# A change to a kernel

A Trainium2 kernel in raw Bass for eight cores. Each change is traced through the code before it is run; then its result is given, and at the end why.

## The inputs

From the reference program:

~~~python
kernel_name = 'mk_prb_d1_jaxref_4096_d99dc6'
def setup_inputs(seed: int = 0):
    np.random.seed(seed)
    _w = jnp.asarray
    def _L0_attn_setup():
        import jax, jax.numpy as jnp
        import numpy as np
        import math
        NUM_HEADS = 32
        HEAD_DIM = 128
        HIDDEN = NUM_HEADS * HEAD_DIM
        BATCH = 2
        SEQ = 2048
        def _alibi_slopes(n_heads):
            closest_pow2 = 2 ** math.floor(math.log2(n_heads))
            base = 2.0 ** (-2.0 ** (-(math.log2(closest_pow2) - 3)))
            slopes = [base ** i for i in range(1, closest_pow2 + 1)]
            if closest_pow2 != n_heads:
                extra_base = 2.0 ** (-2.0 ** (-(math.log2(2 * closest_pow2) - 3)))
                n_extra = min(closest_pow2, n_heads - closest_pow2)
                slopes += [extra_base ** i for i in range(1, 2 * n_extra + 1, 2)]
            return jnp.asarray(slopes, dtype=jnp.float32)
        key = jax.random.key(seed)
        k1, k2, k3, k4 = jax.random.split(key, 4)
        hidden_states = jax.random.normal(k1, (BATCH, SEQ, HIDDEN), dtype=jnp.float32)
        Wq = jax.random.normal(k2, (HIDDEN, HIDDEN), dtype=jnp.float32) * 0.02
        Wkv = jax.random.normal(k3, (HIDDEN, 2 * HEAD_DIM), dtype=jnp.float32) * 0.02
        Wo = jax.random.normal(k4, (HIDDEN, HIDDEN), dtype=jnp.float32) * 0.02
        return {'hidden_states': hidden_states, 'Wq': Wq, 'Wkv': Wkv, 'Wo': Wo}
    _L0_attn_in = _L0_attn_setup()
    def _L0_ffn_setup():
        import jax, jax.numpy as jnp
        import numpy as np
        BLOCK = 32
        key = jax.random.key(seed)
        k1, k2, k3 = jax.random.split(key, 3)
        B, S, I, O = (2, 2048, 4096, 4096)
        A = jax.random.normal(k1, (B, S, I), dtype=jnp.float32)
        w_q = jax.random.randint(k2, (O, I), 0, 255, dtype=jnp.int32)
        scales = jax.random.uniform(k3, (O, I // BLOCK), dtype=jnp.float32) * 0.05
        return {'A': A, 'w_q': w_q, 'scales': scales}
    _L0_ffn_in = _L0_ffn_setup()
    _d = {
        "L0_attn_hidden_states": _L0_attn_in["hidden_states"],
        "L0_attn_Wq": _L0_attn_in["Wq"],
        "L0_attn_Wkv": _L0_attn_in["Wkv"],
        "L0_attn_Wo": _L0_attn_in["Wo"],
        "L0_ffn_w_q": _L0_ffn_in["w_q"],
        "L0_ffn_scales": _L0_ffn_in["scales"],
    }
    _x0 = _d["L0_attn_hidden_states"]
    _d["L0_attn_hidden_states"] = jax.random.normal(jax.random.fold_in(jax.random.key(seed), 1), (4, 2048, 4096), dtype=_x0.dtype)
    del _x0
    return _d
~~~

## The kernel

This version passes the check below.

~~~python
import math
from contextlib import ExitStack
import numpy as np
import ml_dtypes
import concourse.bass as bass
import concourse.mybir as mybir
from concourse.bass_utils import run_bass_kernel_spmd
F32 = mybir.dt.float32
BF16 = mybir.dt.bfloat16
I32 = mybir.dt.int32
AF = mybir.ActivationFunctionType
ALU = mybir.AluOpType
B, S, D = 4, 2048, 4096
NH, HD = 32, 128
NT = 16
NOB = D // 128
ATT_SCALE = 1.0 / math.sqrt(HD)
BIG = 3.0e38
def _alibi_slopes(n_heads):
    cp2 = 2 ** math.floor(math.log2(n_heads))
    base = 2.0 ** (-2.0 ** (-(math.log2(cp2) - 3)))
    slopes = [base ** i for i in range(1, cp2 + 1)]
    if cp2 != n_heads:
        eb = 2.0 ** (-2.0 ** (-(math.log2(2 * cp2) - 3)))
        ne = min(cp2, n_heads - cp2)
        slopes += [eb ** i for i in range(1, 2 * ne + 1, 2)]
    return slopes
SLOPES = [float(s) for s in _alibi_slopes(NH)]
def pos_of(j):
    return 3 - j if j < 4 else j
def j_at(p):
    return 3 - p if p < 4 else p
def key_slot(t):
    return 2 * j_at(t) if t < 8 else 2 * (t - 8) + 1
def load_blocks(half):
    return [2 * j_at(p) + half for p in range(8)] + [2 * i + 1 - half for i in range(8)]
ORDER = [7, 0, 6, 1, 5, 2, 4, 3]
ITEMS = [(h, j) for h in range(NH) for j in ORDER]
NI = len(ITEMS)
LAG = 4
NORM = 2
def chunks_of(j):
    n = 256 * (j + 1)
    return [(0, n)] if n <= 1024 else [(0, 1024), (1024, n)]
def groups_of(j):
    n = 2 * j + 2
    return [(0, n)] if n <= 8 else [(0, n // 2), (n // 2, n)]
CH0, GR0 = [0], [0]
for _h, _j in ITEMS:
    CH0.append(CH0[-1] + len(chunks_of(_j)))
    GR0.append(GR0[-1] + len(groups_of(_j)))
NCH, NGR = CH0[NI], GR0[NI]
Q_FILL = {4: [(0, 0)], 6: [(1, 0)], 8: [(0, 1)], 9: [(1, 1)], 10: [(2, 0)], 11: [(2, 1)],
          12: [(3, 0)], 13: [(3, 1)], 15: [(4, 0)], 16: [(4, 1)]}
NH1 = 5
QG = []
for _t in range(NT + 1):
    QG += Q_FILL.get(_t, [])
NQ1 = len(QG)
QG += [(h, qc) for h in range(NH1, NH) for qc in range(2)]
QIDX = {g: i for i, g in enumerate(QG)}
PAIR = 9
QSTEPS = (len(QG) - NQ1) // 2 * PAIR
def q_done(h):
    return max(QIDX[(h, 0)], QIDX[(h, 1)]) + 1
def q_upto(g):
    if g < 0:
        return 0
    p, r = g // PAIR, g % PAIR + 1
    return min((len(QG) - NQ1) * 32, 64 * p + (r * 8 if r <= 4 else 32 + (r - 4) * 32 // 5))
FF0 = QSTEPS + 4
NSTEP = NI + LAG + 1
def f_upto(g):
    if g < NI:
        return max(0, (g + 1 - FF0) * 32 // (NI - FF0))
    return 32 + (g + 1 - NI) * 32 // (NSTEP - NI)
def build_rel(half):
    out = np.zeros((128, 2048), dtype=np.float64)
    qi = np.arange(128)[:, None]
    for s in range(16):
        off = (s // 2 * 2 + half if s % 2 == 0 else s // 2 * 2 + 1 - half) * 128
        k = off + np.arange(128)[None, :] - (14 + half) * 128 - qi
        out[:, s * 128:(s + 1) * 128] = np.where(k <= 0, k, -1e30)
    return out.astype(np.float32)
BASE = 16512
O_XNT = BASE
O_QAT = O_XNT + 65536
O_KT = O_QAT + 65536
O_VT = O_KT + 4096
O_WQ = O_VT + 4096
O_R = O_WQ + 16384
O_SB = O_R + 8192
O_PB = O_SB + 12288
O_PT = O_PB + 12288
O_SM = O_PT + 18432
def build_nc():
    nc = bass.Bass("TRN2", target_bir_lowering=False)
    x_d = nc.dram_tensor("x", [S, D], F32, kind="ExternalInput").ap()
    xT_d = nc.dram_tensor("xT", [D, 1024], F32, kind="ExternalInput").ap()
    wq_d = nc.dram_tensor("wq", [NH, 128, 32 * 128], F32, kind="ExternalInput").ap()
    wkv_d = nc.dram_tensor("wkv", [128, 32 * 256], F32, kind="ExternalInput").ap()
    wo_d = nc.dram_tensor("wo", [NOB, 128, 32 * 128], F32, kind="ExternalInput").ap()
    wqi_d = nc.dram_tensor("wqi", [NOB, 128, 32 * 128], I32, kind="ExternalInput").ap()
    scales_d = nc.dram_tensor("scales", [128, D], F32, kind="ExternalInput").ap()
    ident_d = nc.dram_tensor("ident", [128, 128], F32, kind="ExternalInput").ap()
    rel_d = nc.dram_tensor("rel", [128, 2048], F32, kind="ExternalInput").ap()
    out_d = nc.dram_tensor("out", [D, 1024], F32, kind="ExternalOutput").ap()
    at = nc.alloc_sbuf_tensor_at
    xnt = at("xnt", [128, 32 * 1024], BF16, offset=O_XNT)
    qat = at("qat", [128, NH * 1024], BF16, offset=O_QAT)
    kt = at("kt", [128, 2048], BF16, offset=O_KT)
    vt = at("vt", [128, 2048], BF16, offset=O_VT)
    wqs = at("wqs", [128, 2 * D], BF16, offset=O_WQ)
    xblk = at("xblk", [128, 3 * D], F32, offset=O_QAT + 8 * 2048)
    xn_tm = at("xn_tm", [128, 2 * D], BF16, offset=O_R)
    wkvb = at("wkvb", [128, 32 * 256], BF16, offset=O_R + 16384)
    xnto = at("xnto", [128, 2 * D], BF16, offset=O_R + 32768)
    knat = at("knat", [128, 2 * 128], BF16, offset=O_R + 49152)
    rel = at("rel_s", [128, 2048], F32, offset=O_R)
    sb = at("sb", [128, 3072], F32, offset=O_SB)
    pb = at("pb", [128, 2 * 2048 + 2 * 1024], BF16, offset=O_PB)
    pt = at("pt", [128, 18 * 512], BF16, offset=O_PT)
    wit = [at("wit0", [128, D], BF16, offset=O_WQ), at("wit1", [128, D], BF16, offset=O_R),
           at("wit2", [128, D], BF16, offset=O_PB)]
    wot = [at("wot0", [128, D], BF16, offset=O_WQ + 8192), at("wot1", [128, D], BF16, offset=O_SB),
           at("wot2", [128, D], BF16, offset=O_PT), at("wot3", [128, D], BF16, offset=O_PT + 8192)]
    xo = [at("xo0", [128, 1024], F32, offset=O_SB + 8192), at("xo1", [128, 1024], F32, offset=O_PB + 8192),
          at("xo2", [128, 1024], F32, offset=O_KT)]
    ident = at("ident_s", [128, 128], BF16, offset=O_SM)
    sct = at("sct", [128, 3 * 128], F32, offset=O_SM + 256)
    lnst = at("lnst", [128, 2 * 48], F32, offset=O_SM + 1792)
    lnag = at("lnag", [128, 2 * 2], F32, offset=O_SM + 2176)
    lnmv = at("lnmv", [128, 2 * 4], F32, offset=O_SM + 2208)
    mx = at("mx", [128, 4 * 2], F32, offset=O_SM + 2240)
    sm = at("sm", [128, 4], F32, offset=O_SM + 2272)
    rc = at("rc", [128, 4], F32, offset=O_SM + 2304)
    with ExitStack() as stk:
        sem = lambda name: stk.enter_context(nc.semaphore(name))
        ld = [sem(f"ld{i}") for i in range(3)]
        ident_ld = sem("ident_ld")
        wkv_ld = sem("wkv_ld")
        rel_ld = sem("rel_ld")
        sc_ld = [sem(f"sc_ld{i}") for i in range(3)]
        wq_ld = [sem(f"wq_ld{i}") for i in range(2)]
        wo_ld = [sem(f"wo_ld{i}") for i in range(4)]
        wi_ld = [sem(f"wi_ld{i}") for i in range(3)]
        xt_ld = [sem(f"xt_ld{i}") for i in range(3)]
        so = [sem(f"so{i}") for i in range(3)]
        ln_step = sem("ln_step")
        ln_var = sem("ln_var")
        ln_std = sem("ln_std")
        ln_ok = sem("ln_ok")
        xn_ok = sem("xn_ok")
        tr_ok = sem("tr_ok")
        xe_ok = sem("xe_ok")
        kv_ok = sem("kv_ok")
        ke_ok = sem("ke_ok")
        kt_ok = sem("kt_ok")
        kte_ok = sem("kte_ok")
        q_ok = sem("q_ok")
        qa_ok = sem("qa_ok")
        qv_ok = sem("qv_ok")
        sc_ok = sem("sc_ok")
        mx_ok = sem("mx_ok")
        ex_ok = sem("ex_ok")
        rc_ok = sem("rc_ok")
        pn_ok = sem("pn_ok")
        pt_ok = sem("pt_ok")
        pe_ok = sem("pe_ok")
        av_ok = sem("av_ok")
        ao_ok = sem("ao_ok")
        d0_ok = sem("d0_ok")
        dq_ok = sem("dq_ok")
        of_ok = sem("of_ok")
        oo_ok = sem("oo_ok")
        cmb_ok = sem("cmb_ok")
        st1 = ExitStack()
        en = st1.enter_context
        psKV = en(nc.psum_tensor("psKV", [128, 1024], F32))
        psKT = en(nc.psum_tensor("psKT", [128, 1024], BF16))
        en(nc.psum_tensor("ps_pad", [128, 512], F32))
        psT = en(nc.psum_tensor("psT", [128, 2048], BF16))
        psV = en(nc.psum_tensor("psV", [128, 512], F32))
        psQ = en(nc.psum_tensor("psQ", [128, 512], F32))
        st1.close()
        st2 = ExitStack()
        psS = st2.enter_context(nc.psum_tensor("psS", [128, 2048], F32))
        st2.close()
        st3 = ExitStack()
        psE = st3.enter_context(nc.psum_tensor("psE", [128, 4096], F32))
        st3.close()
        def q_bank(i):
            return psV if i < NQ1 and i % 2 == 1 else psQ
        def p_slice(g, n):
            p0 = g // 2 % 2 * 2048 if g % 2 == 0 else 4096 + g // 2 % 2 * 1024
            return pb[:, p0:p0 + n]
        def s_slice(g, a, b):
            s0 = 0 if g % 2 == 0 else 2048
            return sb[:, s0 + a:s0 + b]
        def e_bank(ob, half):
            bank = ((7, 1), (2, 3))[ob % 2][half]
            return psE[:, bank * 512:(bank + 1) * 512]
        def sync_program(e):
            for t in range(NT):
                if t >= 3:
                    e.wait_ge(xn_ok, t - 2)
                s = 2 - t % 3
                e.dma_start(out=xblk[:, s * D:(s + 1) * D], in_=x_d[t * 128:(t + 1) * 128, :]).then_inc(ld[t % 3], 16)
            for ob in range(3):
                e.dma_start(out=sct[:, ob * 128:(ob + 1) * 128],
                            in_=scales_d[:, ob * 128:(ob + 1) * 128]).then_inc(sc_ld[ob], 16)
            e.wait_ge(tr_ok, 4 * 15)
            e.dma_start(out=rel[:], in_=rel_d).then_inc(rel_ld, 16)
            for ob in range(NOB + 1):
                if ob < NOB:
                    if ob >= 3:
                        e.wait_ge(so[ob % 3], 16 * (ob // 3))
                    if ob == 0:
                        e.wait_ge(ex_ok, NI)
                    if ob == 1:
                        e.wait_ge(pt_ok, NGR)
                    if ob == 2:
                        e.wait_ge(sc_ok, NCH)
                    e.dma_start(out=xo[ob % 3][:], in_=xT_d[ob * 128:(ob + 1) * 128, :]).then_inc(xt_ld[ob % 3], 16)
                    if ob + 3 < NOB:
                        if ob == 0:
                            e.wait_ge(d0_ok, 4)
                        else:
                            e.wait_ge(dq_ok, ob)
                        e.dma_start(out=sct[:, (ob % 3) * 128:(ob % 3 + 1) * 128],
                                    in_=scales_d[:, (ob + 3) * 128:(ob + 4) * 128]).then_inc(sc_ld[ob % 3], 16)
                if ob >= 1:
                    o = ob - 1
                    e.wait_ge(cmb_ok, 2 * (o + 1))
                    e.dma_start(out=out_d[o * 128:(o + 1) * 128, :], in_=xo[o % 3][:]).then_inc(so[o % 3], 16)
            for i in range(3):
                e.wait_ge(so[i], 16 * ((NOB - i + 2) // 3))
        def gpsimd_program(e):
            e.dma_start(out=ident[:], in_=ident_d).then_inc(ident_ld, 16)
            e.wait_ge(ld[0], 16)
            e.dma_start(out=wkvb[:], in_=wkv_d).then_inc(wkv_ld, 16)
            e.wait_ge(ld[2], 16)
            for h in range(NH):
                if h >= 2:
                    e.wait_ge(q_ok, q_done(h - 2))
                e.dma_start(out=wqs[:, (h % 2) * D:(h % 2 + 1) * D], in_=wq_d[h]).then_inc(wq_ld[h % 2], 16)
            e.wait_ge(q_ok, q_done(NH - 2))
            e.dma_start(out=wit[0][:], in_=wqi_d[0]).then_inc(wi_ld[0], 16)
            e.wait_ge(q_ok, q_done(NH - 1))
            e.dma_start(out=wot[0][:], in_=wo_d[0]).then_inc(wo_ld[0], 16)
            e.wait_ge(mx_ok, NCH)
            e.dma_start(out=wit[1][:], in_=wqi_d[1]).then_inc(wi_ld[1], 16)
            e.wait_ge(ex_ok, NI)
            e.dma_start(out=wot[1][:], in_=wo_d[1]).then_inc(wo_ld[1], 16)
            e.wait_ge(pt_ok, NGR)
            e.dma_start(out=wit[2][:], in_=wqi_d[2]).then_inc(wi_ld[2], 16)
            e.wait_ge(av_ok, 2 * NH)
            for ob in range(2, 4):
                e.dma_start(out=wot[ob][:], in_=wo_d[ob]).then_inc(wo_ld[ob], 16)
            for ob in range(3, NOB):
                e.wait_ge(of_ok, ob - 2)
                e.dma_start(out=wit[ob % 3][:], in_=wqi_d[ob]).then_inc(wi_ld[ob % 3], 16)
                if ob + 1 < NOB:
                    e.wait_ge(oo_ok, ob - 2)
                    e.dma_start(out=wot[(ob + 1) % 4][:], in_=wo_d[ob + 1]).then_inc(wo_ld[(ob + 1) % 4], 16)
        def vector_program(e):
            def ln_stats(t):
                s, b2 = 2 - t % 3, t % 2
                e.wait_ge(ld[t % 3], 16 * (t // 3 + 1))
                for c in range(8):
                    ins = e.bn_stats(lnst[:, b2 * 48 + c * 6:b2 * 48 + (c + 1) * 6],
                                     xblk[:, s * D + c * 512:s * D + (c + 1) * 512])
                ins.then_inc(ln_step, 1)
                e.wait_ge(ln_step, 3 * t + 1)
                if t >= 2:
                    e.wait_ge(xn_ok, t - 1)
                e.bn_aggr(lnag[:, b2 * 2:(b2 + 1) * 2], lnst[:, b2 * 48:(b2 + 1) * 48]).then_inc(ln_step, 1)
                e.wait_ge(ln_step, 3 * t + 2)
                e.tensor_scalar(lnmv[:, b2 * 4:b2 * 4 + 1], lnag[:, b2 * 2 + 1:b2 * 2 + 2],
                                1e-5, None, ALU.add).then_inc(ln_var, 1)
                e.wait_ge(ln_std, t + 1)
                e.reciprocal(lnmv[:, b2 * 4 + 2:b2 * 4 + 3], lnmv[:, b2 * 4 + 1:b2 * 4 + 2]).then_inc(ln_step, 1)
                e.wait_ge(ln_step, 3 * t + 3)
                e.scalar_tensor_tensor(lnmv[:, b2 * 4 + 3:b2 * 4 + 4], lnag[:, b2 * 2:b2 * 2 + 1], -1.0,
                                       lnmv[:, b2 * 4 + 2:b2 * 4 + 3], ALU.mult, ALU.mult).then_inc(ln_ok, 1)
            def kv_evict(t):
                e.wait_ge(kv_ok, t + 1)
                if t >= 2:
                    e.wait_ge(kt_ok, t - 1)
                k0 = t % 2 * 512
                s = key_slot(t)
                e.tensor_copy(knat[:, t % 2 * 128:(t % 2 + 1) * 128], psKV[:, k0:k0 + 128])
                e.tensor_copy(vt[:, s * 128:(s + 1) * 128], psKV[:, k0 + 128:k0 + 256]).then_inc(ke_ok, 1)
            def kt_evict(t):
                s = key_slot(t)
                e.wait_ge(kt_ok, t + 1)
                e.tensor_copy(kt[:, s * 128:(s + 1) * 128], psKT[:, t % 2 * 128:(t % 2 + 1) * 128]).then_inc(kte_ok, 1)
            ln_stats(0)
            for t in range(NT + 1):
                if t + 1 < NT:
                    ln_stats(t + 1)
                if t >= 2:
                    kt_evict(t - 2)
                if t >= 1:
                    kv_evict(t - 1)
            kt_evict(NT - 1)
            def q_evict(i):
                h, qc = QG[i]
                e.wait_ge(q_ok, i + 1)
                e.tensor_scalar(qat[:, h * 1024 + qc * 512:h * 1024 + (qc + 1) * 512], psQ[:],
                                ATT_SCALE / SLOPES[h], None, ALU.mult).then_inc(qv_ok, 1)
            def row_min(g, k):
                h, j = ITEMS[g]
                c = CH0[g] + k
                a, b = chunks_of(j)[k]
                n = 256 * (j + 1)
                e.wait_ge(sc_ok, c + 1)
                if k == 0 and g >= 2:
                    e.wait_ge(ex_ok, g - 1)
                if c == 0:
                    e.wait_ge(rel_ld, 16)
                if k == 1:
                    e.wait_ge(mx_ok, c)
                prev = BIG if k == 0 else mx[:, g % 4 * 2:g % 4 * 2 + 1]
                e.tensor_tensor_reduce(s_slice(g, a, b), psS[:, c % 2 * 1024:c % 2 * 1024 + b - a],
                                       rel[:, 2048 - n + a:2048 - n + b], -SLOPES[h], prev, ALU.add, ALU.min,
                                       mx[:, g % 4 * 2 + k:g % 4 * 2 + k + 1]).then_inc(mx_ok, 1)
            def row_reciprocal(g):
                e.wait_ge(ex_ok, g + 1)
                e.reciprocal(rc[:, g % 4:g % 4 + 1], sm[:, g % 4:g % 4 + 1]).then_inc(rc_ok, 1)
            def normalise(g):
                n = 256 * (ITEMS[g][1] + 1)
                e.wait_ge(rc_ok, g + 1)
                e.tensor_scalar(p_slice(g, n), p_slice(g, n), rc[:, g % 4:g % 4 + 1], None,
                                ALU.mult).then_inc(pn_ok, 1)
            def av_evict(i):
                h, lo = i // 2, i % 2
                q0 = h * 1024 + (0 if lo else 512)
                e.wait_ge(av_ok, i + 1)
                e.tensor_copy(qat[:, q0:q0 + 512], psV[:]).then_inc(ao_ok, 1)
            def dequant_part(k):
                e.wait_ge(wi_ld[0], 16)
                e.wait_ge(sc_ld[0], 16)
                w = wit[0][:, k * 1024:(k + 1) * 1024].rearrange("p (t c) -> p t c", c=128)
                sc = bass.AP(sct, 0, [[3 * 128, 128], [0, 8], [1, 128]])
                e.scalar_tensor_tensor(w, w, 128.0, sc, ALU.subtract, ALU.mult).then_inc(d0_ok, 1)
            for g in range(NSTEP):
                for i in range(NQ1, len(QG)):
                    if q_upto(g - 2) < (i - NQ1 + 1) * 32 <= q_upto(g - 1):
                        q_evict(i)
                if g < NI:
                    row_min(g, 0)
                if NORM <= g < NI + NORM:
                    row_reciprocal(g - NORM)
                if g < NI and len(chunks_of(ITEMS[g][1])) == 2:
                    row_min(g, 1)
                if NORM <= g < NI + NORM:
                    normalise(g - NORM)
                if g >= 8 and g % 8 == LAG - 1:
                    av_evict(2 * (g // 8 - 1))
                if g >= 8 and g % 8 == LAG:
                    av_evict(2 * (g // 8 - 1) + 1)
                if QSTEPS <= g < QSTEPS + 4:
                    dequant_part(g - QSTEPS)
            def dequant(ob):
                b3 = ob % 3
                e.wait_ge(wi_ld[b3], 16 * (ob // 3 + 1))
                e.wait_ge(sc_ld[b3], 16 * (ob // 3 + 1))
                w = wit[b3][:].rearrange("p (t c) -> p t c", c=128)
                sc = bass.AP(sct, b3 * 128, [[3 * 128, 128], [0, 32], [1, 128]])
                e.scalar_tensor_tensor(w, w, 128.0, sc, ALU.subtract, ALU.mult).then_inc(dq_ok, 1)
            def combine(ob, half):
                xt = xo[ob % 3][:, half * 512:(half + 1) * 512]
                if ob == 0:
                    e.wait_ge(oo_ok, 1)
                else:
                    e.wait_ge(of_ok, ob + 1)
                e.wait_ge(xt_ld[ob % 3], 16 * (ob // 3 + 1))
                e.tensor_tensor(xt, e_bank(ob, half), xt, ALU.add).then_inc(cmb_ok, 1)
            dequant(1)
            for ob in range(NOB):
                if ob + 2 < NOB:
                    dequant(ob + 2)
                combine(ob, 0)
                combine(ob, 1)
        def scalar_program(e):
            def std(t):
                b2 = t % 2
                e.wait_ge(ln_var, t + 1)
                e.activation(lnmv[:, b2 * 4 + 1:b2 * 4 + 2], lnmv[:, b2 * 4:b2 * 4 + 1], AF.Sqrt).then_inc(ln_std, 1)
            def normed(t):
                s, b2 = 2 - t % 3, t % 2
                e.wait_ge(ln_ok, t + 1)
                if t >= 2:
                    e.wait_ge(tr_ok, 4 * (t - 1))
                e.activation(xn_tm[:, b2 * D:(b2 + 1) * D], xblk[:, s * D:(s + 1) * D], AF.Identity,
                             bias=lnmv[:, b2 * 4 + 3:b2 * 4 + 4], scale=lnmv[:, b2 * 4 + 2:b2 * 4 + 3]
                             ).then_inc(xn_ok, 1)
            def q_evict(h, qc):
                i = QIDX[(h, qc)]
                e.wait_ge(q_ok, i + 1)
                e.mul(qat[:, h * 1024 + qc * 512:h * 1024 + (qc + 1) * 512], q_bank(i)[:],
                      ATT_SCALE / SLOPES[h]).then_inc(qa_ok, 1)
            std(0)
            normed(0)
            for t in range(NT + 1):
                if t < NT:
                    if t >= 10:
                        e.wait_ge(kv_ok, t - 1)
                    for gr in range(4):
                        if gr == 3 and t + 1 < NT:
                            std(t + 1)
                        e.wait_ge(tr_ok, t * 4 + gr + 1)
                        if t < 8:
                            dst = bass.AP(xnt, (gr * 8) * 1024 + t * 128, [[32 * 1024, 128], [1024, 8], [1, 128]])
                        else:
                            dst = bass.AP(xnto, t % 2 * D + gr * 1024, [[2 * D, 128], [128, 8], [1, 128]])
                        e.copy(dst, psT[:, gr % 2 * 1024:(gr % 2 + 1) * 1024].rearrange("p (i c) -> p i c", c=128)
                               ).then_inc(xe_ok, 1)
                    if t + 1 < NT:
                        normed(t + 1)
                for h, qc in Q_FILL.get(t, []):
                    q_evict(h, qc)
            def exps(g):
                h, j = ITEMS[g]
                n = 256 * (j + 1)
                k = len(chunks_of(j)) - 1
                e.wait_ge(mx_ok, CH0[g + 1])
                if g >= 4:
                    e.wait_ge(pt_ok, GR0[g - 3])
                e.activation(p_slice(g, n), s_slice(g, 0, n), AF.Exp, bias=mx[:, g % 4 * 2 + k:g % 4 * 2 + k + 1],
                             scale=-1.0, accum_out=sm[:, g % 4:g % 4 + 1]).then_inc(ex_ok, 1)
            def pt_evict(g, k):
                h, j = ITEMS[g]
                i = GR0[g] + k
                a, b = groups_of(j)[k]
                e.wait_ge(pt_ok, i + 1)
                if k == 0 and g % 8 < 2 and h >= 1:
                    e.wait_ge(av_ok, 2 * (h - 1) + 1 + g % 8)
                c0 = a * 512 + (j - 4) * 128 if j >= 4 else (18 - b) * 512 + (3 - j) * 128
                e.copy(bass.AP(pt, c0, [[18 * 512, 128], [512, b - a], [1, 128]]),
                       psT[:, i % 2 * 1024:i % 2 * 1024 + (b - a) * 128].rearrange("p (i c) -> p i c", c=128)
                       ).then_inc(pe_ok, 1)
            for g in range(NI + LAG):
                if g >= LAG:
                    for k in range(len(groups_of(ITEMS[g - LAG][1]))):
                        pt_evict(g - LAG, k)
                if g < NI:
                    exps(g)
        def tensor_program(e):
            def q_matmul(i, dt):
                h, qc = QG[i]
                if dt == 0:
                    e.wait_ge(wq_ld[h % 2], 16 * (h // 2 + 1))
                    if NQ1 > i >= 2:
                        e.wait_ge(qa_ok, i - 1)
                    if i >= NQ1:
                        e.wait_ge(qa_ok, NQ1)
                    if i > NQ1:
                        e.wait_ge(qv_ok, i - NQ1)
                w0 = h % 2 * D + dt * 128
                ins = e.matmul(q_bank(i)[:], wqs[:, w0:w0 + 128],
                               xnt[:, dt * 1024 + qc * 512:dt * 1024 + (qc + 1) * 512],
                               start=(dt == 0), stop=(dt == 31))
                if dt == 31:
                    ins.then_inc(q_ok, 1)
            def x_transposes(t, gr):
                gid = t * 4 + gr
                if gr == 0:
                    e.wait_ge(xn_ok, t + 1)
                if gid == 0:
                    e.wait_ge(ident_ld, 16)
                if gid >= 2:
                    e.wait_ge(xe_ok, gid - 1)
                for i in range(8):
                    x0 = t % 2 * D + (gr * 8 + i) * 128
                    ins = e.transpose(psT[:, gid % 2 * 1024 + i * 128:gid % 2 * 1024 + (i + 1) * 128],
                                      xn_tm[:, x0:x0 + 128], ident[:])
                ins.then_inc(tr_ok, 1)
            def k_transpose(t):
                e.wait_ge(ke_ok, t + 1)
                if t >= 2:
                    e.wait_ge(kte_ok, t - 1)
                e.transpose(psKT[:, t % 2 * 128:(t % 2 + 1) * 128], knat[:, t % 2 * 128:(t % 2 + 1) * 128],
                            ident[:]).then_inc(kt_ok, 1)
            def kv_product(t, d0, d1):
                if d0 == 0:
                    e.wait_ge(xe_ok, 4 * (t + 1))
                    if t == 0:
                        e.wait_ge(wkv_ld, 16)
                    if t >= 2:
                        e.wait_ge(ke_ok, t - 1)
                for dt in range(d0, d1):
                    if t < 8:
                        lhsT = xnt[:, dt * 1024 + t * 128:dt * 1024 + (t + 1) * 128]
                    else:
                        lhsT = xnto[:, t % 2 * D + dt * 128:t % 2 * D + (dt + 1) * 128]
                    ins = e.matmul(psKV[:, t % 2 * 512:t % 2 * 512 + 256], lhsT, wkvb[:, dt * 256:(dt + 1) * 256],
                                   start=(dt == 0), stop=(dt == 31))
                if d1 == 32:
                    ins.then_inc(kv_ok, 1)
            for t in range(NT + 1):
                if t < NT:
                    x_transposes(t, 0)
                    x_transposes(t, 1)
                if t >= 2:
                    k_transpose(t - 2)
                if t >= 1:
                    kv_product(t - 1, 0, 10)
                if t < NT:
                    x_transposes(t, 2)
                if t >= 1:
                    kv_product(t - 1, 10, 20)
                if t < NT:
                    x_transposes(t, 3)
                if t >= 1:
                    kv_product(t - 1, 20, 32)
                for h, qc in Q_FILL.get(t, []):
                    for dt in range(32):
                        if t == NT and dt == 20:
                            k_transpose(NT - 1)
                        q_matmul(QIDX[(h, qc)], dt)
            def scores(g):
                h, j = ITEMS[g]
                p0 = h * 1024 + pos_of(j) * 128
                if g % 8 == 0 and h < NH1:
                    e.wait_ge(qa_ok, q_done(h))
                if g % 8 == 0 and h >= NH1:
                    e.wait_ge(qv_ok, q_done(h) - NQ1)
                if g == 0:
                    e.wait_ge(kte_ok, NT)
                for k, (a, b) in enumerate(chunks_of(j)):
                    c = CH0[g] + k
                    if c >= 2:
                        e.wait_ge(mx_ok, c - 1)
                    for k0 in range(a, b, 512):
                        k1 = min(b, k0 + 512)
                        ins = e.matmul(psS[:, c % 2 * 1024 + k0 - a:c % 2 * 1024 + k1 - a], qat[:, p0:p0 + 128],
                                       kt[:, k0:k1], start=True, stop=True)
                    ins.then_inc(sc_ok, 1)
            def p_transposes(g):
                h, j = ITEMS[g]
                n = 256 * (j + 1)
                e.wait_ge(pn_ok, g + 1)
                for k, (a, b) in enumerate(groups_of(j)):
                    gid = GR0[g] + k
                    if gid >= 2:
                        e.wait_ge(pe_ok, gid - 1)
                    for i in range(b - a):
                        kb = a + i if j >= 4 else b - 1 - i
                        ins = e.transpose(psT[:, gid % 2 * 1024 + i * 128:gid % 2 * 1024 + (i + 1) * 128],
                                          p_slice(g, n)[:, kb * 128:(kb + 1) * 128], ident[:])
                    ins.then_inc(pt_ok, 1)
            def by_v(i):
                h, lo = i // 2, i % 2
                e.wait_ge(pe_ok, GR0[8 * h + 7 + lo])
                if i >= 1:
                    e.wait_ge(ao_ok, i)
                nkb = 8 if lo else 16
                for kb in range(nkb):
                    if lo:
                        w = (4 - kb // 2) * 128
                        rhs, o0 = pt[:, (17 - kb) * 512:(17 - kb) * 512 + w], 0
                    else:
                        o0 = max(0, kb // 2 - 4) * 128
                        rhs, w = pt[:, kb * 512 + o0:(kb + 1) * 512], 512 - o0
                    ins = e.matmul(psV[:, o0:o0 + w], vt[:, kb * 128:(kb + 1) * 128], rhs,
                                   start=(kb == 0), stop=(kb == nkb - 1))
                ins.then_inc(av_ok, 1)
            def f_matmul(ob, dt, half, first, final):
                return e.matmul(e_bank(ob, half), wit[ob % 3][:, dt * 128:(dt + 1) * 128],
                                xnt[:, dt * 1024 + half * 512:dt * 1024 + (half + 1) * 512], start=first, stop=final)
            for g in range(NSTEP):
                if g < NI:
                    scores(g)
                if g >= 8 and g % 8 == LAG - 1:
                    by_v(2 * (g // 8 - 1))
                if g >= 8 and g % 8 == LAG:
                    by_v(2 * (g // 8 - 1) + 1)
                if LAG <= g < NI + LAG:
                    p_transposes(g - LAG)
                for m in range(q_upto(g - 1) if g else 0, q_upto(g)):
                    q_matmul(NQ1 + m // 32, m % 32)
                for m in range(f_upto(g - 1), f_upto(g)):
                    if m == 0:
                        e.wait_ge(d0_ok, 4)
                        e.wait_ge(qv_ok, len(QG) - NQ1)
                    if m == 32:
                        e.wait_ge(mx_ok, NCH)
                    ins = f_matmul(0, m % 32, m // 32, m % 32 == 0, False)
                    if m == 63:
                        ins.then_inc(of_ok, 1)
            for ob in range(NOB):
                e.wait_ge(wo_ld[ob % 4], 16 * (ob // 4 + 1))
                if ob == 0:
                    e.wait_ge(ao_ok, 2 * NH)
                if ob == 1:
                    e.wait_ge(mx_ok, NCH)
                if ob >= 2:
                    e.wait_ge(cmb_ok, 2 * (ob - 1))
                for h in range(NH):
                    for half in range(2):
                        ins = e.matmul(e_bank(ob, half), wot[ob % 4][:, h * 128:(h + 1) * 128],
                                       qat[:, h * 1024 + half * 512:h * 1024 + (half + 1) * 512],
                                       start=(ob > 0 and h == 0), stop=(ob == 0 and h == NH - 1))
                ins.then_inc(oo_ok, 1)
                if ob == 0:
                    continue
                e.wait_ge(dq_ok, ob)
                for dt in range(32):
                    for half in range(2):
                        ins = f_matmul(ob, dt, half, False, dt == 31)
                ins.then_inc(of_ok, 1)
        with nc.Block() as block:
            block.sync(sync_program)
            block.gpsimd(gpsimd_program)
            block.vector(vector_program)
            block.scalar(scalar_program)
            block.tensor(tensor_program)
    mybir.codegen_inst_isa_subclasses(nc)
    return nc
def _feature_order():
    return np.arange(D).reshape(128, 32).T.reshape(-1)
def _tiled(w, cols):
    runs = w.shape[1] // cols
    return np.ascontiguousarray(w.reshape(128, 32, runs, cols).transpose(2, 0, 1, 3)).reshape(runs, 128, 32 * cols)
def kernel(L0_attn_hidden_states, L0_attn_Wq, L0_attn_Wkv, L0_attn_Wo,
           L0_ffn_w_q, L0_ffn_scales):
    x = np.asarray(L0_attn_hidden_states, dtype=np.float32)
    wq = _tiled(np.asarray(L0_attn_Wq, dtype=np.float32), 128)
    wkv = _tiled(np.asarray(L0_attn_Wkv, dtype=np.float32), 256)[0]
    wo = np.asarray(L0_attn_Wo, dtype=np.float32)
    wo = np.ascontiguousarray(wo.reshape(NH, 128, NOB, 128).transpose(2, 1, 0, 3)).reshape(NOB, 128, NH * 128)
    wqi = _tiled(np.asarray(L0_ffn_w_q, dtype=np.int32).T, 128)
    scales = np.ascontiguousarray(np.asarray(L0_ffn_scales, dtype=np.float32).T)
    nc = build_nc()
    in_maps = []
    for c in range(8):
        b, half = c // 2, c % 2
        perm = np.concatenate([np.arange(t * 128, (t + 1) * 128) for t in load_blocks(half)])
        in_maps.append({
            "x": np.ascontiguousarray(x[b][perm][:, _feature_order()]),
            "xT": np.ascontiguousarray(x[b][perm[:1024]].T),
            "wq": wq, "wkv": wkv, "wo": wo, "wqi": wqi, "scales": scales,
            "ident": np.eye(128, dtype=np.float32),
            "rel": build_rel(half),
        })
    res = run_bass_kernel_spmd(nc, in_maps, core_ids=list(range(8)))
    out = np.empty((B, S, D), dtype=np.float32)
    for c in range(8):
        b, half = c // 2, c % 2
        oc = np.asarray(res.results[c]["out"], dtype=np.float32)
        for i, t in enumerate(load_blocks(half)[:8]):
            out[b, t * 128:(t + 1) * 128, :] = oc[:, i * 128:(i + 1) * 128].T
    return out
~~~

## The check

Each version is built for the chip and then run in the instruction-level simulator with its race detector on. The run must end, and the outputs must be finite and agree with the reference within bounds. A version can fail by a data race, a semaphore race, a deadlock, NaN or inf, wrong values, a read of memory that it has not written, or a refusal by the build. The simulator fills memory that was never written with NaN and refuses most reads of bytes that still belong to an earlier tile.

## Change 1, to the kernel above

~~~diff
--- before.py
+++ after.py
@@ -50,16 +50,17 @@
     CH0.append(CH0[-1] + len(chunks_of(_j)))
     GR0.append(GR0[-1] + len(groups_of(_j)))
 NCH, NGR = CH0[NI], GR0[NI]
-Q_FILL = {4: [(0, 0)], 6: [(1, 0)], 8: [(0, 1)], 9: [(1, 1)], 10: [(2, 0)], 11: [(2, 1)],
-          12: [(3, 0)], 13: [(3, 1)], 15: [(4, 0)], 16: [(4, 1)]}
-NH1 = 5
+Q_FILL = {4: [(0, 0)], 5: [(1, 0)], 8: [(0, 1), (1, 1)]}
+for _h in range(2, 10):
+    Q_FILL[_h + 7] = [(_h, 0), (_h, 1)]
+NH1 = 10
 QG = []
 for _t in range(NT + 1):
     QG += Q_FILL.get(_t, [])
 NQ1 = len(QG)
 QG += [(h, qc) for h in range(NH1, NH) for qc in range(2)]
 QIDX = {g: i for i, g in enumerate(QG)}
-PAIR = 9
+PAIR = 11
 QSTEPS = (len(QG) - NQ1) // 2 * PAIR
 def q_done(h):
     return max(QIDX[(h, 0)], QIDX[(h, 1)]) + 1
@@ -67,7 +68,7 @@
     if g < 0:
         return 0
     p, r = g // PAIR, g % PAIR + 1
-    return min((len(QG) - NQ1) * 32, 64 * p + (r * 8 if r <= 4 else 32 + (r - 4) * 32 // 5))
+    return min((len(QG) - NQ1) * 32, 64 * p + (r * 32 // 5 if r <= 5 else 32 + (r - 5) * 32 // 6))
 FF0 = QSTEPS + 4
 NSTEP = NI + LAG + 1
 def f_upto(g):
~~~

### Trace

1. Hunks in order.
 - `Q_FILL` and `NH1 = 10` move heads 0 to 9 (20 groups) into the load phase. This touches banks psQ and psV, `qat` heads 8 and 9 (bytes under `xblk`), `wq_ld`, `q_ok`, `qa_ok`, and every loop that iterates `Q_FILL.get(t, [])`.
 - `PAIR = 11` gives QSTEPS 22·11 = 242 and FF0 246.
 - `q_upto` gets a 5+6 split.

2. Group list: t=4 (0,0); t=5 (1,0); t=8 (0,1),(1,1); t=9..16 both halves of heads 2..9. So NQ1 = 20. `xnt` columns: (0,0) and (1,0) need tokens 0..3, and `kv_product(3)` at t=4 has already waited `xe_ok` 16. At t=8, `kv_product(7)` has waited `xe_ok` 32, so qc=1 is complete.

3. Are the projection banks recycled safely? Group i waits `qa_ok` i-1, so group i-2, the former user of the same bank, has been evicted. At t=16 group 18 waits 17 and group 19 waits 18. The first later group waits `qa_ok` NQ1 = 20. The wait values hold.

4. Are the weight slots safe? q_done(0)=3, q_done(1)=4, q_done(2)=6. The load of h waits q_done(h-2), after both groups of the slot's former head. Head t-7 at iteration t needs only head t-9 finished, so gpsimd does not stall in a cycle.

5. Do heads 8 and 9 overwrite live x data? `xblk` starts at O_QAT + 16384, exactly head 8. Slot 0 spans heads 8..15, and `2 - t % 3` gives slot 0 to t=14 last. Head 8 is evicted by ScalarE after `q_ok`, from matmuls behind `x_transposes(15, 0)`, which waited `xn_ok` 16. Counts 15 and 16 mean normed(14) and normed(15) completed, and normed(14) waited `ln_ok` behind the statistics. The load of t=14 was waited through `ld[2]`. Heads 8 and 9 are clear.

6. Is there a cycle between ScalarE and TensorE? ScalarE iteration t evicts after its transposes' copies and normed(t+1). TensorE iteration t needs only evictions of iteration t-1. VectorE `ln_stats(t+1)` needs std(t+1), which precedes the evictions. No cycle appears.

7. The last trip, t = NT = 16, on TensorE: `for h, qc in Q_FILL.get(t, [])` now visits (9,0) and (9,1); before there was one entry, (4,1). Inside sits `if t == NT and dt == 20: k_transpose(NT - 1)`. Does it run twice? Nothing limits it to one group, so k_transpose(15) is issued in group 18 and again in group 19.

8. Effect of the second call. Transposes 0..14 bring `kt_ok` to 15, and the first k_transpose(15) to 16. VectorE's `kt_evict(15)` waits `kt_ok` 16 and then reads psKT[:, 128:256]. The second call waits `ke_ok` 16 and `kte_ok` 14 only, both already satisfied, then writes psKT[:, 128:256] again and raises `kt_ok` to 17.

9. Does any wait between the two calls order the write after that read? In between come group 18's dt 20..31 and group 19's dt 0..20, whose waits are `wq_ld[1]` and `qa_ok` 18. `qa_ok` comes from ScalarE evictions of earlier groups and does not imply `kte_ok` 16. The only wait for it, `e.wait_ge(kte_ok, NT)`, stands in `scores(0)`, after the second transpose. So a TensorE write and a VectorE read of the same psKT bytes are unordered. The Trainium skill's PSUM page states that a TensorE write and a VectorE read on one bank and quadrant at once is a collision, not arbitrated. About 32 matmuls of distance is timing, not ordering.

10. Remaining hunk: q_upto gives r=5 → 32 and r=11 → 64. Head 10+p finishes at step 11p+10 and is first scored at 80+8p; for p=21 that is 241 against 248. Group 44 is evicted at VectorE step 242, before `qv_ok` 44 is needed at step 246. f_upto(255) = 10·32//10 = 32, so the halves join correctly.

11. Weighing: the duplicate transpose rewrites identical bytes, so values, waits and termination would survive. The extra increment is on the same in-order engine with no later `kt_ok` wait, so it confuses no count. What remains is the unordered psKT write against kt_evict(15), present on every schedule as a missing order. The forecast is a data race on psKT, reported by the race detector.

Verdict before the run: it fails with a data race (chance of passing: 4 in 100).

### Result

The version failed with a data race.

~~~text
PsumBankConflict: PSUM bank conflict (core 0): PE WRITE(psKT) and the earlier DVE READ(psKT) both use PSUM bank 2, partitions 0-31, and nothing orders them: the earlier instruction is DVE instruction #240 and engine PE is only synchronized with DVE instructions through #239.
Prior Instruction I-877 : DVE TensorCopy out=[dt.bfloat16@kt_45_set+1920:[[2048, 128], [1, 128]]] in=[dt.bfloat16@psKT_set+128:[[1024, 128], [1, 128]]]  update:S[kte_ok]++1
Current Instruction I-7264 :  PE Matmult out=[dt.bfloat16@psKT_set+128:[[1024, 128], [1, 128]]] in=[dt.bfloat16@ident_s_67_set:[[128, 128], [1, 128]], dt.bfloat16@knat_52_set+128:[[256, 128], [1, 128]]] start_tensor_calc=True stop_tensor_calc=True is_transpose=True tile_size=(128, 128) tile_position=(0, 0)  update:S[kt_ok]++1
~~~

## Trying a fix

Steps 7 to 9 found it: I-877, DVE instruction #240, is `kt_evict(15)`; I-7264 is the second `k_transpose(15)`, in group 19, with PE ordered only through #239. The call must run once, in group 18, so the repeat must go.

~~~diff
--- before.py
+++ after.py
@@ -519,5 +519,5 @@
                 for h, qc in Q_FILL.get(t, []):
                     for dt in range(32):
-                        if t == NT and dt == 20:
+                        if t == NT and qc == 0 and dt == 20:
                             k_transpose(NT - 1)
                         q_matmul(QIDX[(h, qc)], dt)
~~~

At t = NT the groups are (9, 0) and (9, 1), so `qc == 0` leaves exactly one transpose, and `kt_ok` ends at 16. It still precedes `scores(0)`, whose `kte_ok` wait of NT covers psKT. The remaining risk is a fault that the first one hid: the later projection steps, the early feed-forward matmuls from step 246, or heads 8 and 9 over `xblk`. Recounting their waits shows no missing order, so a pass is expected. Chance of passing: 93 in 100.

The patched version passed the check.

The run confirms that one transpose suffices and that no second fault showed; the patched version was not run on a chip. The patch cures the fault by removing the repeated call, and gives up no overlap and no part of the change. The cause's "must run once, in group 18" is too strict: `qc == 1` would place it in group 19, after `ke_ok` 16 and before `scores(0)`. A repeat placed behind a wait for `kte_ok` NT would also be ordered after the read, though it would do nothing useful.

## Why change 1 failed

The deciding rule, from the detector's message and the PSUM page, is that two engines on one bank and quadrant must be ordered. By that page an overlap on a chip raises PSUM_COLLISION, and the colliding read mostly returns wrong data; whether these two overlap there is not run. Before the change, the single entry `(4, 1)` at 16 kept the call to one run.

The trace in hindsight. Steps 7 to 9 decided it.

Step 1, "move heads 0 to 9 (20 groups)": the old `Q_FILL` already held heads 0 to 4, so the change moves heads 5 to 9, 10 groups, and makes 20 in all.

Step 2, "tokens 0..3": a `qc` half is 512 columns of `xnt`, so (0,0) and (1,0) need token blocks 0..3 of 128 tokens each; the wait it names covers them.

Step 9, "group 19's dt 0..20": the call precedes `q_matmul` at dt 20, so it is dt 0..19; 12 + 20 gives the stated 32.

Step 6, "needs only evictions of iteration t-1": `x_transposes(t, 2)` waits `xe_ok` 4t+1, raised by ScalarE in iteration t; at t=8 the projections need groups 0 and 1, evicted at t=4 and 5.

Step 10, "Group 44": in the numbering of steps 3 and 7 this is group 63, (31, 1), the 44th of the later groups; the steps 242 and 246 are right for it.

Step 11, "values, waits and termination would survive": by the PSUM page a colliding read mostly returns wrong data, so values need not survive an overlap.

The failing run settles the missing psKT order. The patched version keeps the new `Q_FILL`, `PAIR` and `q_upto`, so its pass in the simulator supports steps 2 to 5 and 10 there.

To carry over. When a change adds entries to a table that drives a loop, check each call guarded only by the outer index and an inner step: it may now run once per entry, with waits that cover one run only.
